# A change to a kernel

A Trainium2 kernel in raw Bass for eight cores. Each change is traced through the code before it is run; then its result is given, and at the end why.

## The inputs

From the reference program:

~~~python
kernel_name = 'mk_seq_postln_d1_jaxref_1024_dd55cb'
def setup_inputs(seed: int = 0):
    np.random.seed(seed)
    _w = jnp.asarray
    def _L0_attn_setup():
        import jax, jax.numpy as jnp
        import numpy as np
        B, S, HID = (2, 2048, 1024)
        NH, NKV, D = (16, 4, 64)
        SCALE = 1.0 / np.sqrt(D).astype(np.float32)
        SOFTCAP = 30.0
        WINDOW = 1024
        NEG = -1e+30
        key = jax.random.key(seed)
        kx, kq, kk, kv, ko = jax.random.split(key, 5)
        std = 0.02
        return {'x': jax.random.normal(kx, (B, S, HID), jnp.float32), 'Wq': jax.random.normal(kq, (NH * D, HID), jnp.float32) * std, 'Wk': jax.random.normal(kk, (NKV * D, HID), jnp.float32) * std, 'Wv': jax.random.normal(kv, (NKV * D, HID), jnp.float32) * std, 'Wo': jax.random.normal(ko, (HID, NH * D), jnp.float32) * std}
    _L0_attn_in = _L0_attn_setup()
    def _L0_ffn_setup():
        import jax, jax.numpy as jnp
        import numpy as np
        EPS = 1e-05
        def _quantize(W):
            gamma = jnp.mean(jnp.abs(W))
            return jnp.clip(jnp.round(W / (gamma + EPS)), -1.0, 1.0)
        key = jax.random.key(seed)
        k_x, k_w1, k_b1, k_w2, k_b2 = jax.random.split(key, 5)
        n_embd = 1024
        d_ff = 4 * n_embd
        B, S = (4, 4096)
        bound1 = 1.0 / np.sqrt(n_embd)
        bound2 = 1.0 / np.sqrt(d_ff)
        x = jax.random.normal(k_x, (B, S, n_embd), dtype=jnp.float32)
        W1 = jax.random.uniform(k_w1, (d_ff, n_embd), jnp.float32, -bound1, bound1)
        b1 = jax.random.uniform(k_b1, (d_ff,), jnp.float32, -bound1, bound1)
        W2 = jax.random.uniform(k_w2, (n_embd, d_ff), jnp.float32, -bound2, bound2)
        b2 = jax.random.uniform(k_b2, (n_embd,), jnp.float32, -bound2, bound2)
        return {'x': x, 'W1': W1, 'b1': b1, 'W2': W2, 'b2': b2}
    _L0_ffn_in = _L0_ffn_setup()
    _d = {
        "L0_attn_x": _L0_attn_in["x"],
        "L0_attn_Wq": _L0_attn_in["Wq"],
        "L0_attn_Wk": _L0_attn_in["Wk"],
        "L0_attn_Wv": _L0_attn_in["Wv"],
        "L0_attn_Wo": _L0_attn_in["Wo"],
        "L0_ffn_W1": _L0_ffn_in["W1"],
        "L0_ffn_b1": _L0_ffn_in["b1"],
        "L0_ffn_W2": _L0_ffn_in["W2"],
        "L0_ffn_b2": _L0_ffn_in["b2"],
    }
    _x0 = _d["L0_attn_x"]
    _d["L0_attn_x"] = jax.random.normal(jax.random.fold_in(jax.random.key(seed), 1), (4, 4096, 1024), dtype=_x0.dtype)
    del _x0
    return _d
~~~

## The kernel

This version passes the check below. Parts that the changes do not touch are left out, as marked.

~~~python
import numpy as np
import ml_dtypes
from contextlib import ExitStack
import concourse.bass as bass
import concourse.mybir as mybir
from concourse.bass_utils import run_bass_kernel_spmd
F32 = mybir.dt.float32
BF16 = mybir.dt.bfloat16
FP8 = mybir.dt.float8e4
AF = mybir.ActivationFunctionType
ALU = mybir.AluOpType
AX = mybir.AxisListType
NEG = -1.0e30
ROUND = 12582912.0
B, S, DM = 4, 4096, 1024
NH, NKV, HD = 16, 4, 64
WINDOW = 1024
QTOK = 2048
CTX = 3072
DCH = DM // 128
NCB = CTX // 512
NBLK = QTOK // 512
NREL = 9
CTXCH = CTX // 128
DFF = 4096
NFC = DFF // 128
EPS = 1e-5
QCNT = float(DM * DFF)
NUNIT = 32
NTILE = NUNIT * NREL
NCHUNK = NTILE // 3
NSLOT = 130
NRING = 6
NPASS = 64
NQO = 2
def spread(slots, first, per, items):
    for n, item in enumerate(items):
        slots[first + int(n / per)].append(item)
def f1_items(k):
    return [("f1", k, fc) for fc in range(NFC)]
def f2_items(k, lo, hi):
    return [("f2", k, dc * 4 + q) for dc in range(lo, hi) for q in range(4)]
def wo_items(k):
    return [("wo", k, hc) for hc in range(DCH)]
def k_item(cb, p):
    return ("k", cb, p)
def v_items(cb):
    return [("v", cb, 0), ("v", cb, 1)]
def q_items(cb, half):
    return [("q", cb, half * 4 + j) for j in range(4)]
def unit(u):
    blk, rest = divmod(u, 8)
    p, j = divmod(rest, 4)
    return blk, p, blk * 4 + j
PROLOGUE = (q_items(2, 0) + [("k", 0, 0), ("s", 0, 0), ("s", 1, 0)] + v_items(0)
            + [("s", 2, 0), ("s", 3, 0), ("k", 1, 0), ("s", 4, 0)])
SQRT_OF = {("st1", 0): 0, ("st1", 1): 1, ("st2", 0): 2, ("st1", 2): 3, ("st2", 1): 4,
           ("st1", 3): 5, ("st2", 2): 6, ("st2", 3): 7}
COST = {"gamma": 1.25, "cast1": 0.5, "center": 0.8, "rstd1": 3.4, "norm1": 0.8, "scale1": 0.8, "clip": 0.8}
ROOM = (2.6, 3.8, 1.3)
EARLY = ("norm1",)
def plan():
    fill = [[] for _ in range(NSLOT)]
    spread(fill, 0, 2, [k_item(2, 0)] + v_items(1) + v_items(2))
    spread(fill, 3, 1.63,
           [k_item(0, 1), k_item(1, 1), k_item(2, 1)] + q_items(2, 1)
           + [k_item(3, 0)] + v_items(3) + q_items(3, 0) + [k_item(3, 1)]
# ... lines 68 to 75 left out
    for dc in range(1, 4):
        first += wo_items(1)[3 * dc - 3:3 * dc] + f2_items(0, dc, dc + 1)
    first += f2_items(0, 4, 5) + [("st1", 1, 0), ("st1", 1, 1)] + f2_items(0, 5, 8)
    spread(fill, 51, 2.25, first)
    spread(fill, 70, 3.3,
           f1_items(1)[:6] + [("st2", 0, 0), ("st2", 0, 1)] + f1_items(1)[6:]
           + f2_items(1, 0, 1) + wo_items(2) + f2_items(1, 1, 4)
           + [("st1", 2, 0), ("st1", 2, 1)] + f2_items(1, 4, 8))
    late = (f1_items(2)[:6] + [("st2", 1, 0), ("st2", 1, 1)] + f1_items(2)[6:]
            + f2_items(2, 0, 1) + wo_items(3) + f2_items(2, 1, 4)
            + [("st1", 3, 0), ("st1", 3, 1)] + f2_items(2, 4, 8)
            + f1_items(3)[:6] + [("st2", 2, 0), ("st2", 2, 1)] + f1_items(3)[6:]
            + f2_items(3, 0, 8) + [("st2", 3, 0), ("st2", 3, 1)])
    spread(fill, 93, 4, late)
    where = {item: c for c in range(NSLOT) for item in fill[c]}
    aux = [[] for _ in range(NSLOT)]
    used = [0.0] * NSLOT
    def pack(first, tasks, over=0.0):
        c = first
        for task in tasks:
            while used[c] + COST[task[0]] > ROOM[c % 3] + over and c < NSLOT - 1:
                c += 1
            aux[c].append(task)
            used[c] += COST[task[0]]
    sqrt_at, square_at = {}, {}
    for k in range(NBLK):
# ... lines 102 to 105 left out
        if k == 0:
            pack(c, [("center", k, dc) for dc in range(DCH)], 4.0)
        sqrt_at[c + 1] = SQRT_OF[("st1", k)]
        pack(c + 1, [("rstd1", k, 0)], 4.0)
        pack(c + 2, [("norm1", k, dc) for dc in range(DCH)], 2.2)
        assert all(("norm1", k, dc) not in aux[n] for dc in range(DCH)
                   for n in range(where[("f1", k, 0)], NSLOT))
        if k == 0:
            pack(where[("f1", k, 0)], [("scale1", k, dc) for dc in range(DCH)])
        c = where[("st2", k, 1)] + (1 if k < 3 else 0)
        sqrt_at[c] = SQRT_OF[("st2", k)]
        aux[c + (1 if k < 3 else 0)].append(("rstd2", k, 0))
    pack(2, [("gamma", i, 0) for i in range(32)])
    aux[19].append(("thr", 0, 0))
    for n, i in enumerate(range(32, NPASS)):
        pack(20 + n * 4 // 5, [("gamma", i, 0)], 1.3)
    assert all(("gamma", 31, 0) not in aux[c] for c in range(19, NSLOT))
    assert all(("gamma", 63, 0) not in aux[c] for c in range(46, NSLOT))
    aux[46].append(("thr", 1, 0))
    for n, i in enumerate(range(32, NPASS)):
        pack(47 + n // 2, [("clip", i, 0)], 0.5)
    return fill, aux, sqrt_at, square_at
FILL, AUX, SQRT_AT, SQUARE_AT = plan()
WHERE = {item: c for c in range(NSLOT) for item in FILL[c]}
AUX_AT = {task: c for c in range(NSLOT) for task in AUX[c]}
def group_table():
    groups, scalar_n, vector_n = {}, 0, 0
    order = [(item, "v") for item in PROLOGUE if item[0] != "s"]
    for c in range(NSLOT):
        for pos, item in enumerate(FILL[c]):
            few = len(FILL[c]) < 3
            order.append((item, "s" if item[0] == "f1" and pos in (0, 2) and not few else "v"))
    n = 0
    for item, who in order:
        if item[0] == "f2" and item[2] % 4:
            groups[item] = groups[(item[0], item[1], item[2] // 4 * 4)]
            continue
        if who == "s":
            scalar_n += 1
            groups[item] = (n, "s", scalar_n)
        else:
            vector_n += 1
            groups[item] = (n, "v", vector_n)
        n += 1
    return groups
GROUP = group_table()
BY_INDEX = {v[0]: v for v in GROUP.values()}
def tile_table():
    tiles, last = {}, []
    for c in range(NSLOT):
        for kind, k, j in FILL[c]:
            if kind == "wo":
                key = ("wo", k, j)
            elif kind == "f1":
                key = ("f1", k, j // 2)
            elif kind == "f2":
                key = ("f2", k, j // 2)
            else:
                continue
            if key not in tiles:
                tiles[key] = len(last)
                last.append(0)
            last[tiles[key]] = GROUP[(kind, k, j)][0]
    return tiles, last
TILES, TILE_LAST = tile_table()
QUANT_AT = ([20 + n * 5 // 6 for n in range(32)] + [47 + n * 3 // 5 for n in range(32)])
def sync_order():
    at = {GROUP[item][0]: c for item, c in WHERE.items()}
    free = max(WHERE[("k", 5, 1)], WHERE[("q", 5, 3)]) + 1
    loads = []
    for i in range(NPASS):
        loads.append((AUX_AT[("gamma", i - 4, 0)] if i >= 4 else -1, "gamma", i, 0))
        loads.append((QUANT_AT[max(i - 3, 0)], "quant", i, 0))
    for (kind, k, t), m in TILES.items():
        key = at[TILE_LAST[m - NRING]] if m >= NRING else free
        if k == 0 and kind != "wo":
            key = max(key, QUANT_AT[(0 if kind == "f1" else 32) + 2 * t + 1] + 1)
        loads.append((key, kind, k, t))
    loads.append((AUX_AT[("gamma", NPASS - 1, 0)] + 1, "x", 1, 0))
    loads.append((WHERE[("wo", 2, 0)] - 2, "x", 2, 0))
    loads.append((WHERE[("wo", 3, 0)] - 2, "x", 3, 0))
    return sorted(loads, key=lambda load: load[0])
SEMS = ("consts", "xf0", "xf1", "xcast", "lds", "vrl", "bl", "gwk", "gwv", "gwq0", "gwq1", "xb0", "xb1", "xb2", "xb3", "wos",
        "qin0", "qin1", "qin2", "qin3", "q1red", "gpart", "thr", "vch",
        "qld0", "qld1", "qld2", "q2cmp", "qout0", "qout1", "xc", "xn", "xc2", "sq1", "qclip",
        "score", "tanh", "expd", "pv", "normd", "g", "ga", "gd",
        "w0", "w1", "w2", "w3", "w4", "w5", "xl0", "xl1",
        "cast1", "cast2", "var", "sqd", "rs1", "rs2", "x2b", "gch", "ln2o", "ln2v", "ost0", "ost1", "ost3")
def build_nc():
    nc = bass.Bass("TRN2", target_bir_lowering=False)
    xP = nc.dram_tensor("xP", [NCB, 128, DCH * 512], F32, kind="ExternalInput").ap()
    wqP = nc.dram_tensor("wqP", [2, 128, DCH * 512], F32, kind="ExternalInput").ap()
    wkP = nc.dram_tensor("wkP", [128, DCH * 256], F32, kind="ExternalInput").ap()
    wvP = nc.dram_tensor("wvP", [128, DCH * 256], F32, kind="ExternalInput").ap()
    woP = nc.dram_tensor("woP", [DCH, 128, DCH * 128], F32, kind="ExternalInput").ap()
    w1P = nc.dram_tensor("w1P", [32, 128, 1024], F32, kind="ExternalInput").ap()
    w2P = nc.dram_tensor("w2P", [32, 128, 1024], F32, kind="ExternalInput").ap()
    b1c = nc.dram_tensor("b1c", [128, NFC], F32, kind="ExternalInput").ap()
    b2c = nc.dram_tensor("b2c", [128, DCH], F32, kind="ExternalInput").ap()
    trimask = nc.dram_tensor("trimask", [128, 1024], BF16, kind="ExternalInput").ap()
    identin = nc.dram_tensor("identin", [128, 128], BF16, kind="ExternalInput").ap()
    validrep = nc.dram_tensor("validrep", [128, CTXCH * 64], BF16, kind="ExternalInput").ap()
    outP = nc.dram_tensor("outP", [NBLK, 128, DCH * 512], F32, kind="ExternalOutput").ap()
    wob = nc.dram_tensor("wob", [DCH, 128, DCH * 128], BF16).ap()
    w1q = nc.dram_tensor("w1q", [16, 128, 2048], FP8).ap()
    w2q = nc.dram_tensor("w2q", [16, 128, 2048], FP8).ap()
    es = ExitStack()
    with es:
        sem = {name: es.enter_context(nc.semaphore(name)) for name in SEMS}
        sb = lambda name, shape, dt: es.enter_context(nc.sbuf_tensor(name, shape, dt))
        ps = lambda name, shape: es.enter_context(nc.psum_tensor(name, shape, F32))
# ... lines 217 to 220 left out
        ones_bf = sb("ones_bf", [128, 128], BF16)
# ... lines 222 to 229 left out
        KT = sb("KT", [128, 2 * CTX], BF16)
        Vv = sb("Vv", [128, CTXCH * 256], BF16)
        vrep = sb("vrep", [128, CTXCH * 64], BF16)
        QT = sb("QT", [128, NBLK * DCH * 512], BF16)
        QT_r = QT[:].rearrange("p (b c q) -> p b c q", b=NBLK, c=DCH)
# ... lines 235 to 239 left out
        rstd1 = sb("rstd1", [128, 512], F32)
        mean2 = sb("mean2", [128, 512], F32)
        rstd2 = sb("rstd2", [128, 512], F32)
        var_sb = sb("var_sb", [128, 512], F32)
# ... lines 244 to 246 left out
        with ExitStack() as early:
            sbe = lambda name, shape, dt: early.enter_context(nc.sbuf_tensor(name, shape, dt))
# ... lines 249 to 263 left out
        sq2 = sb("sq2", [128, DCH * 512], BF16)
        x2 = [x2a, x2b_t]
        ring8 = [r[:].bitcast(FP8) for r in ring]
        spsP = [ps(f"spsP{i}", [128, 1024]) for i in range(2)]
        pvO = ps("pvO", [128, 512])
        pvD = ps("pvD", [128, 512])
        gps = [ps(f"gps{i}", [128, 512]) for i in range(2)]
        xbuf_of = {2: (0, 0), 0: (1, 16), 1: (2, 16), 3: (3, 16), 4: (1, 32), 5: (2, 32)}
        def g_done(item):
            return GROUP[item][0] + 1
        def weight(tile, fc_or_dc):
            return ring8[TILES[tile] % NRING][:, fc_or_dc * 128:(fc_or_dc + 1) * 128]
        def p_sync(sync):
            def load_tile(kind, k, t):
                m = TILES[(kind, k, t)]
                if m >= NRING:
                    sync.wait_ge(sem["g"], TILE_LAST[m - NRING] + 1)
                else:
                    sync.wait_ge(sem["g"], max(g_done(("k", 5, 1)), g_done(("q", 5, 3))))
                if kind == "wo" and k == 0:
                    sync.wait_ge(sem["wos"], 16 * DCH)
                if kind == "wo":
                    dst, src = ring[m % NRING][:, :], wob[t]
                else:
                    item = t if kind == "f1" else 16 + t
                    if k == 0:
                        for n in (2 * item, 2 * item + 1):
                            sync.wait_ge(sem[f"qout{n % NQO}"], 16 * (n // NQO + 1))
                    dst, src = ring8[m % NRING][:, :], (w1q if kind == "f1" else w2q)[t]
                sync.dma_start(dst, src).then_inc(sem[f"w{m % NRING}"], 16)
            def x_load(k):
                if k >= 2:
                    sync.wait_ge(sem[f"ost{k % 2}"], 16 * (k // 2))
                if k == 1:
                    sync.wait_ge(sem["q1red"], NPASS)
                sync.dma_start(x2[k % 2][:, :], xP[k + 2]).then_inc(sem[f"xl{k % 2}"], 16)
            def gamma_load(i):
                if i >= 4:
                    sync.wait_ge(sem["q1red"], i - 3)
                src = w1P[i] if i < 32 else w2P[i - 32]
                sync.dma_start(qin[i % 4][:, :], src).then_inc(sem[f"qin{i % 4}"], 16)
            def quant_load(i):
                if i == 0:
                    sync.wait_ge(sem["q1red"], 30)
                if i >= 3:
                    sync.wait_ge(sem["q2cmp"], i - 2)
                src = w1P[i] if i < 32 else w2P[i - 32]
                sync.dma_start(qld[i % 3][:, :], src).then_inc(sem[f"qld{i % 3}"], 16)
            for h in range(2):
                c = slice(h * 2048, (h + 1) * 2048)
                sync.dma_start(x2a[:, c], xP[2][:, c]).then_inc(sem[f"xf{h}"], 16)
            sync.dma_start(id_sb[:, :], identin).then_inc(sem["lds"], 16)
            sync.dma_start(tri_sb[:, :], trimask).then_inc(sem["lds"], 16)
            sync.dma_start(b1_sb[:, :], b1c).then_inc(sem["bl"], 16)
            sync.dma_start(b2_sb[:, :], b2c).then_inc(sem["bl"], 16)
            sync.wait_ge(sem["gwk"], 16)
            sync.dma_start(vrep[:, :], validrep).then_inc(sem["vrl"], 16)
            sync.wait_ge(sem["xb2"], 16)
            for _, kind, a, b in sync_order():
                if kind == "gamma":
                    gamma_load(a)
                elif kind == "quant":
                    quant_load(a)
                elif kind == "x":
                    x_load(a)
                else:
                    load_tile(kind, a, b)
            for dc in range(DCH):
                sync.wait_ge(sem["ln2v"], dc + 1)
                sync.dma_start(outP[3][:, dc * 512:(dc + 1) * 512],
                               x2[1][:, dc * 512:(dc + 1) * 512]).then_inc(sem["ost3"], 16)
            sync.wait_ge(sem["ost0"], 16 * 2)
            sync.wait_ge(sem["ost1"], 16)
            sync.wait_ge(sem["ost3"], 16 * DCH)
        def p_gpsimd(gpsimd):
            ch = [0]
            def chain(ins):
                ins.then_inc(sem["gch"], 1)
                ch[0] += 1
                gpsimd.wait_ge(sem["gch"], ch[0])
            def xb_load(cb):
                buf, count = xbuf_of[cb]
                if cb == 4:
                    gpsimd.wait_ge(sem["g"], g_done(("k", 0, 1)))
                    gpsimd.wait_ge(sem["q1red"], 6)
                elif cb == 5:
                    gpsimd.wait_ge(sem["g"], g_done(("k", 1, 1)))
                    gpsimd.wait_ge(sem["q1red"], 14)
                gpsimd.dma_start(xb[buf][:, :], xP[cb]).then_inc(sem[f"xb{buf}"], 16)
# ... lines 353 to 382 left out
            def ln1_center(k):
                gpsimd.wait_ge(sem["gd"], GROUP[("st1", k, 0)][2])
                xk = x2[k % 2]
                for dc in range(DCH):
                    c = slice(dc * 512, (dc + 1) * 512)
                    gpsimd.tensor_tensor(xk[:, c], xk[:, c], mean1[:, :], ALU.subtract
                                         ).then_inc(sem["xc"], 1)
            def ln1_scale(k):
                xk = x2[k % 2]
                for dc in range(DCH):
                    c = slice(dc * 512, (dc + 1) * 512)
                    gpsimd.wait_ge(sem["x2b"], DCH * k + dc + 1)
                    gpsimd.tensor_tensor(xk[:, c], xk[:, c], rstd1[:, :], ALU.mult
                                         ).then_inc(sem["xn"], 1)
            def ln2_out(k):
                gpsimd.wait_ge(sem["rs2"], k + 1)
                xk = x2[k % 2]
                for dc in range(DCH):
                    c = slice(dc * 512, (dc + 1) * 512)
                    chain(gpsimd.tensor_tensor(xk[:, c], xk[:, c], mean2[:, :], ALU.subtract))
                    gpsimd.tensor_tensor(xk[:, c], xk[:, c], rstd2[:, :], ALU.mult
                                         ).then_inc(sem["ln2o"], 1)
                gpsimd.wait_ge(sem["ln2o"], (k + 1) * DCH)
                gpsimd.dma_start(outP[k], xk[:, :]).then_inc(sem[f"ost{k % 2}"], 16)
            def ln2_center(k):
                gpsimd.wait_ge(sem["gd"], GROUP[("st2", k, 0)][2])
                xk = x2[k % 2]
                for dc in range(DCH):
                    c = slice(dc * 512, (dc + 1) * 512)
                    gpsimd.tensor_tensor(xk[:, c], xk[:, c], mean2[:, :], ALU.subtract
                                         ).then_inc(sem["xc2"], 1)
            for i in range(NPASS):
                quantize(i)
            ln1_center(1)
            ln1_scale(1)
            ln2_out(0)
            ln1_center(2)
            ln1_scale(2)
            ln2_out(1)
            ln1_center(3)
            ln1_scale(3)
            ln2_out(2)
            ln2_center(3)
        def p_tensor(tensor):
            def bank(item):
                n = GROUP[item][0]
                if n >= 2:
                    _, who, count = BY_INDEX[n - 2]
                    tensor.wait_ge(sem["ga" if who == "s" else "gd"], count)
                return gps[n % 2]
            def evacuated(item):
                _, who, count = GROUP[item]
                tensor.wait_ge(sem["ga" if who == "s" else "gd"], count)
            def have_x(cb):
                buf, count = xbuf_of[cb]
                if cb != 2:
                    tensor.wait_ge(sem[f"xb{buf}"], count)
                return xb[buf]
            def tile_in(tile):
                m = TILES[tile]
                tensor.wait_ge(sem[f"w{m % NRING}"], 16 * (m // NRING + 1))
            def proj_k(cb, p):
                x = have_x(cb)
                tensor.wait_ge(sem["gwk"], 16)
                out = bank(("k", cb, p))
                for dc in range(DCH):
                    mm = tensor.matmul(out[:, :], wk_bf[:, dc * 256 + p * 128: dc * 256 + p * 128 + 128],
                                       x[:, dc * 512:(dc + 1) * 512],
                                       start=(dc == 0), stop=(dc == DCH - 1))
                mm.then_inc(sem["g"], 1)
            def proj_v(cb, h):
                x = have_x(cb)
                tensor.wait_ge(sem["gwv"], 16)
                out = bank(("v", cb, h))
                for t in range(2):
                    tc = 2 * h + t
                    for dc in range(DCH):
                        mm = tensor.matmul(out[:, t * 256:(t + 1) * 256],
                                           x[:, dc * 512 + tc * 128: dc * 512 + tc * 128 + 128],
                                           wv_bf[:, dc * 256:(dc + 1) * 256],
                                           start=(dc == 0), stop=(dc == DCH - 1))
                mm.then_inc(sem["g"], 1)
            def proj_q(cb, ch):
                x = have_x(cb)
                tensor.wait_ge(sem[f"gwq{ch // 4}"], 16)
                out = bank(("q", cb, ch))
                for dc in range(DCH):
                    if cb == 2 and ch == 0:
                        tensor.wait_ge(sem["xcast"], dc + 1)
                    c0 = dc * 512 + (ch % 4) * 128
                    mm = tensor.matmul(out[:, :], wq_h[ch // 4][:, c0:c0 + 128],
                                       x[:, dc * 512:(dc + 1) * 512],
                                       start=(dc == 0), stop=(dc == DCH - 1))
                mm.then_inc(sem["g"], 1)
            def wo(k, hc):
                tile_in(("wo", k, hc))
                if hc == 0:
                    tensor.wait_ge(sem["normd"], 8 * (k + 1))
                w = ring[TILES[("wo", k, hc)] % NRING]
                out = bank(("wo", k, hc))
                for jc in range(DCH):
                    mm = tensor.matmul(out[:, :], w[:, jc * 128:(jc + 1) * 128], QT_r[:, k, jc, :],
                                       start=(jc == 0), stop=(jc == DCH - 1))
                mm.then_inc(sem["g"], 1)
            def gamma_sums(w):
                tensor.wait_ge(sem["gpart"], w + 1)
                out = bank(("gam", w, 0))
                tensor.matmul(out[:, 0:16], ones_f32[:, :], gpart[:, w * 16:(w + 1) * 16],
                              start=True, stop=True).then_inc(sem["g"], 1)
            def stats(kind, k, which):
                if kind == "st1":
                    s = sem["cast1" if which == 0 else "sq1"]
                else:
                    s = sem["cast2"]
                sq = sq1 if kind == "st1" else sq2
                out = bank((kind, k, which))
                for dc in range(DCH):
                    tensor.wait_ge(s, DCH * k + dc + 1)
                    rhs = QT_r[:, k, dc, :] if which == 0 else sq[:, dc * 512:(dc + 1) * 512]
                    mm = tensor.matmul(out[:, :], ones_bf[:, :], rhs,
                                       start=(dc == 0), stop=(dc == DCH - 1))
                mm.then_inc(sem["g"], 1)
            def ffn1(k, fc):
                tile = ("f1", k, fc // 2)
                tile_in(tile)
                out = bank(("f1", k, fc))
                for dc in range(DCH):
                    if fc == 0:
                        tensor.wait_ge(sem["x2b"], DCH * k + dc + 1)
                    mm = tensor.matmul(out[:, :], weight(tile, (fc % 2) * 8 + dc), QT_r[:, k, dc, :],
                                       start=(dc == 0), stop=(dc == DCH - 1))
                mm.then_inc(sem["g"], 1)
            def ffn2(k, j):
                dc, q = divmod(j, 4)
# ... lines 517 to 520 left out
                    evacuated(("f1", k, NFC - 2))
                out = bank(("f2", k, dc * 4)) if q == 0 else gps[GROUP[("f2", k, j)][0] % 2]
                for i in range(8):
                    fc = q * 8 + i
                    mm = tensor.matmul(out[:, :], weight(tile, fc % 16),
                                       hT[:, fc * 512:(fc + 1) * 512],
                                       start=(fc == 0), stop=(fc == NFC - 1))
                if q == 3:
                    mm.then_inc(sem["g"], 1)
            def item(it):
                kind, k, j = it
                if kind == "k":
                    proj_k(k, j)
                elif kind == "v":
                    proj_v(k, j)
                elif kind == "q":
                    proj_q(k, j)
                elif kind == "wo":
                    wo(k, j)
                elif kind == "gam":
                    gamma_sums(k)
                elif kind == "f1":
                    ffn1(k, j)
                elif kind == "f2":
                    ffn2(k, j)
                else:
                    stats(kind, k, j)
            def scores(T):
# ... lines 549 to 567 left out
                if edge:
                    moff = 0 if t == 0 else 512
                    for par in range(2):
                        mm = tensor.matmul(out[:, par * 512:(par + 1) * 512], id_sb[:, :],
                                           tri_sb[:, moff:moff + 512], start=False, stop=True)
                mm.then_inc(sem["score"], 1)
            def pv(c):
                u, third = divmod(c, 3)
# ... lines 576 to 578 left out
                    tensor.wait_ge(sem["normd"], u)
                P = Pst[c % 2]
# ... lines 581 to 623 left out
        def p_scalar(scalar):
            def relu(it):
                _, k, fc = it
                n = GROUP[it][0]
                scalar.wait_ge(sem["bl"], 16 * 2)
                scalar.wait_ge(sem["g"], n + 1)
                scalar.activation(hT[:, fc * 512:(fc + 1) * 512], gps[n % 2][:, :], AF.Relu,
                                  bias=b1_sb[:, fc:fc + 1], scale=1.0).then_inc(sem["ga"], 1)
            def squares(k):
                for dc in range(DCH):
                    scalar.wait_ge(sem["cast1"], DCH * k + dc + 1)
                    scalar.activation(sq1[:, dc * 512:(dc + 1) * 512], QT_r[:, k, dc, :], AF.Square
                                      ).then_inc(sem["sq1"], 1)
            def sigma(n):
                scalar.wait_ge(sem["var"], n + 1)
                scalar.activation(sig_sb[:, :], var_sb[:, :], AF.Sqrt).then_inc(sem["sqd"], 1)
            def tanh(T):
                scalar.wait_ge(sem["score"], T + 1)
                if T % 3 == 0 and T >= 3:
                    scalar.wait_ge(sem["expd"], T // 3)
                scalar.activation(Tst[:, (T % 3) * 1024:(T % 3 + 1) * 1024], spsP[T % 2][:, :],
                                  AF.Tanh, scale=1.0 / 240.0).then_inc(sem["tanh"], 1)
            scalar.wait_ge(sem["consts"], 1)
            for c in range(NSLOT):
                if c < NCHUNK:
                    for T in range(3 * c, 3 * c + 3):
                        tanh(T)
                if c >= 1 and len(FILL[c - 1]) > 2 and GROUP[FILL[c - 1][2]][1] == "s":
                    relu(FILL[c - 1][2])
                if c < NCHUNK:
                    scalar.wait_ge(sem["tanh"], 3 * c + 3)
                    if c >= 2:
                        scalar.wait_ge(sem["pv"], c - 1)
                    scalar.activation(Pst[c % 2][:, :], Tst[:, :], AF.Exp, bias=cm30[:, :],
                                      scale=30.0).then_inc(sem["expd"], 1)
                if FILL[c] and GROUP[FILL[c][0]][1] == "s":
                    relu(FILL[c][0])
                if c in SQUARE_AT:
                    squares(SQUARE_AT[c])
                if c in SQRT_AT:
                    sigma(SQRT_AT[c])
        def p_vector(vector):
            ch = [0]
            def chain(ins):
                ins.then_inc(sem["vch"], 1)
                ch[0] += 1
                vector.wait_ge(sem["vch"], ch[0])
            cq = [0]
            def normalize(u):
                blk, p, qt = unit(u)
                q0 = (qt % 4) * 128
                vector.wait_ge(sem["pv"], 3 * (u + 1))
                vector.reciprocal(den_sb[:, 0:256], pvD[:, 0:256])
                chain(vector.reciprocal(den_sb[:, 256:512], pvD[:, 256:512]))
                vector.tensor_tensor(
                    QT_r[:, qt // 4, p * 4:(p + 1) * 4, q0:q0 + 128],
                    pvO[:].rearrange("p (c q) -> p c q", c=4),
                    den_sb[:].rearrange("p (c q) -> p c q", c=4), ALU.mult
                ).then_inc(sem["normd"], 1)
            def gamma_reduce(i):
                vector.wait_ge(sem[f"qin{i % 4}"], 16 * (i // 4 + 1))
                vector.tensor_reduce(
                    qred[:, (i % 32) * 8:(i % 32) * 8 + 8], qin[i % 4][:].rearrange("p (a x) -> p a x", a=8),
                    AX.X, ALU.add, apply_absolute_value=True).then_inc(sem["q1red"], 1)
            def gamma_parts(w):
                vector.wait_ge(sem["q1red"], 32 * (w + 1))
                vector.tensor_reduce(
                    gpart[:, w * 16:(w + 1) * 16],
                    qred[:, :].rearrange("p (a x) -> p a x", a=16),
                    AX.X, ALU.add).then_inc(sem["gpart"], 1)
            def thresholds(w):
                chain(vector.tensor_scalar(lim[:, w:w + 1], gsum[:, w:w + 1], 1.0 / QCNT, EPS,
                                           ALU.mult, ALU.add))
                vector.tensor_single_scalar(nlim[:, w:w + 1], lim[:, w:w + 1], -1.0, ALU.mult)
                vector.reciprocal(inv[:, w:w + 1], lim[:, w:w + 1]).then_inc(sem["thr"], 1)
            def cast1(k, dc):
                xk = x2[k % 2]
                c = slice(dc * 512, (dc + 1) * 512)
                if dc == 0:
                    vector.wait_ge(sem["gd"], GROUP[("wo", k, DCH - 1)][2])
                vector.tensor_copy(QT_r[:, k, dc, :], xk[:, c]).then_inc(sem["cast1"], 1)
            def clip(i):
                vector.wait_ge(sem[f"qld{i % 3}"], 16 * (i // 3 + 1))
                vector.tensor_scalar(qld[i % 3][:, :], qld[i % 3][:, :], lim[:, 1:2], nlim[:, 1:2],
                                     ALU.min, ALU.max).then_inc(sem["qclip"], 1)
            def center(k, dc):
                c = slice(dc * 512, (dc + 1) * 512)
                vector.tensor_tensor(x2[k % 2][:, c], x2[k % 2][:, c], mean1[:, :], ALU.subtract
                                     ).then_inc(sem["xc"], 1)
            def scale1(k, dc):
                c = slice(dc * 512, (dc + 1) * 512)
                vector.tensor_tensor(x2[k % 2][:, c], x2[k % 2][:, c], rstd1[:, :], ALU.mult
                                     ).then_inc(sem["xn"], 1)
            def cast2(k, dc):
                xk = x2[k % 2]
                c = slice(dc * 512, (dc + 1) * 512)
                vector.wait_ge(sem["gd"], GROUP[("f2", k, dc * 4)][2])
                chain(vector.tensor_copy(QT_r[:, k, dc, :], xk[:, c]))
                vector.tensor_tensor(sq2[:, c], QT_r[:, k, dc, :], QT_r[:, k, dc, :], ALU.mult
                                     ).then_inc(sem["cast2"], 1)
            def rstd_1(k):
                vector.wait_ge(sem["sqd"], SQRT_OF[("st1", k)] + 1)
                if k >= 1:
                    vector.wait_ge(sem["xn"], DCH * k)
                vector.reciprocal(rstd1[:, :], sig_sb[:, :]).then_inc(sem["rs1"], 1)
            def norm1(k, dc):
                xk = x2[k % 2]
                c = slice(dc * 512, (dc + 1) * 512)
                if dc == 0:
                    vector.wait_ge(sem["rs1"], k + 1)
                vector.wait_ge(sem["xc"], DCH * k + dc + 1)
                vector.tensor_tensor(QT_r[:, k, dc, :], xk[:, c], rstd1[:, :], ALU.mult
                                     ).then_inc(sem["x2b"], 1)
            def rstd_2(k):
                vector.wait_ge(sem["sqd"], SQRT_OF[("st2", k)] + 1)
                vector.reciprocal(rstd2[:, :], sig_sb[:, :]).then_inc(sem["rs2"], 1)
                if k < 3:
                    return
                vector.wait_ge(sem["rs2"], k + 1)
                xk = x2[k % 2]
                for dc in range(DCH):
                    c = slice(dc * 512, (dc + 1) * 512)
                    vector.wait_ge(sem["xc2"], dc + 1)
                    vector.tensor_tensor(xk[:, c], xk[:, c], rstd2[:, :], ALU.mult
                                         ).then_inc(sem["ln2v"], 1)
            def evacuate(it):
                kind, k, j = it
                n = GROUP[it][0]
                src = gps[n % 2]
                if kind == "f2" and j % 4 != 3:
                    return
                vector.wait_ge(sem["g"], n + 1)
                if kind == "k":
                    vector.tensor_copy(KT[:, j * CTX + k * 512: j * CTX + k * 512 + 512], src[:, :]
                                       ).then_inc(sem["gd"], 1)
                elif kind == "v":
                    vector.tensor_copy(Vv[:, (k * 4 + 2 * j) * 256: (k * 4 + 2 * j) * 256 + 512],
                                       src[:, :]).then_inc(sem["gd"], 1)
                elif kind == "q":
                    vector.tensor_copy(QT_r[:, k - 2, j, :], src[:, :]).then_inc(sem["gd"], 1)
                elif kind == "wo":
                    if j == 0 and k >= 1:
                        vector.wait_ge(sem[f"xl{k % 2}"], 16 * ((k + 1) // 2))
                    xs = x2[k % 2][:, j * 512:(j + 1) * 512]
                    vector.tensor_tensor(xs, src[:, :], xs, ALU.add).then_inc(sem["gd"], 1)
                elif kind == "gam":
                    vector.tensor_reduce(
                        gsum[:, k:k + 1], src[:, 0:16], AX.X, ALU.add).then_inc(sem["gd"], 1)
                    vector.wait_ge(sem["gd"], GROUP[it][2])
                elif kind == "f1":
                    vector.wait_ge(sem["bl"], 16 * 2)
                    vector.tensor_scalar(hT[:, j * 512:(j + 1) * 512], src[:, :],
                                         b1_sb[:, j:j + 1], 0.0, ALU.add, ALU.max
                                         ).then_inc(sem["gd"], 1)
                elif kind == "f2":
                    dc = j // 4
                    xs = x2[k % 2][:, dc * 512:(dc + 1) * 512]
                    vector.wait_ge(sem["xn"], DCH * k + dc + 1)
                    vector.scalar_tensor_tensor(xs, src[:, :], b2_sb[:, dc:dc + 1], xs,
                                                ALU.add, ALU.add).then_inc(sem["gd"], 1)
                    cast2(k, dc)
                else:
                    mean = mean1 if kind == "st1" else mean2
                    if j == 0:
                        if kind == "st2" and k >= 1:
                            vector.wait_ge(sem["ln2o"], DCH * k)
                        vector.tensor_single_scalar(mean[:, :], src[:, :], 1.0 / DM, ALU.mult
                                                    ).then_inc(sem["gd"], 1)
                        vector.wait_ge(sem["gd"], GROUP[it][2])
                    else:
                        m = SQRT_OF[(kind, k)]
                        if m >= 1:
                            vector.wait_ge(sem["rs1"], sum(1 for key, o in SQRT_OF.items()
                                                           if o < m and key[0] == "st1"))
                            vector.wait_ge(sem["rs2"], sum(1 for key, o in SQRT_OF.items()
                                                           if o < m and key[0] == "st2"))
                        chain(vector.tensor_tensor(var_sb[:, :], mean[:, :], mean[:, :], ALU.mult))
                        vector.scalar_tensor_tensor(var_sb[:, :], src[:, :], 1.0 / DM, var_sb[:, :],
                                                    ALU.mult, ALU.subtract).then_inc(sem["gd"], 1)
                        vector.wait_ge(sem["gd"], GROUP[it][2])
                        vector.tensor_scalar(var_sb[:, :], var_sb[:, :], 0.0, EPS, ALU.max, ALU.add
                                             ).then_inc(sem["var"], 1)
            def side_work(task):
                kind, k, j = task
                if kind == "gamma":
                    gamma_reduce(k)
                elif kind == "thr":
                    thresholds(k)
                elif kind == "rstd1":
                    rstd_1(k)
                elif kind == "cast1":
                    cast1(k, j)
                elif kind == "norm1":
                    norm1(k, j)
                elif kind == "center":
                    center(k, j)
                elif kind == "scale1":
                    scale1(k, j)
                elif kind == "clip":
                    clip(k)
                else:
                    rstd_2(k)
# ... lines 826 to 834 left out
                    evacuate(it)
            for c in range(NSLOT):
                for w in range(2):
                    if ("gam", w, 0) in FILL[c]:
                        gamma_parts(w)
                for task in AUX[c]:
                    if task[0] in EARLY:
                        side_work(task)
                for it in FILL[c][:2]:
                    if GROUP[it][1] == "v":
                        evacuate(it)
                first = 1 if c % 3 == 2 and AUX[c] and AUX[c][0][0] == "gamma" else 0
                for task in AUX[c][:first]:
                    side_work(task)
                if c % 3 == 2 and c < NCHUNK:
                    normalize(c // 3)
                for it in FILL[c][2:]:
                    if GROUP[it][1] == "v":
                        evacuate(it)
                for task in AUX[c][first:]:
                    if task[0] not in EARLY:
                        side_work(task)
        with nc.Block() as blk:
            blk.sync(p_sync)
            blk.gpsimd(p_gpsimd)
            blk.tensor(p_tensor)
            blk.vector(p_vector)
            blk.scalar(p_scalar)
    return nc
_NC = None
def _get_nc():
    global _NC
    if _NC is None:
        _NC = build_nc()
    return _NC
def _rows(a, lead):
    return a.reshape(lead, 128, -1).transpose(1, 0, 2)
def _host_inputs(inputs):
# ... lines 873 to 901 left out
    trim = np.ascontiguousarray(
        np.concatenate([np.tile(m0, (1, 4)), np.tile(m8, (1, 4))],
# ... lines 904 to 927 left out
def kernel(**inputs):
    nc = _get_nc()
    in_maps = _host_inputs(inputs)
    res = run_bass_kernel_spmd(nc, in_maps, core_ids=list(range(8)))
    out = np.empty((B, S, DM), dtype=np.float32)
    for c in range(8):
        b, h = c // 2, c % 2
        o = res.results[c]["outP"].reshape(NBLK, 128, DCH, 512)
        out[b, h * QTOK:(h + 1) * QTOK, :] = o.transpose(0, 3, 2, 1).reshape(QTOK, DM)
    return out
~~~

## The check

Each version is built for the chip and then run in the instruction-level simulator with its race detector on. The run must end, and the outputs must be finite and agree with the reference within bounds. A version can fail by a data race, a semaphore race, a deadlock, NaN or inf, wrong values, a read of memory that it has not written, or a refusal by the build. The simulator fills memory that was never written with NaN and refuses most reads of bytes that still belong to an earlier tile.

## Change 1, to the kernel above

~~~diff
--- before.py
+++ after.py
@@ -29,10 +29,11 @@
 NUNIT = 32
 NTILE = NUNIT * NREL
 NCHUNK = NTILE // 3
-NSLOT = 130
+NSLOT = 133
 NRING = 6
 NPASS = 64
 NQO = 2
+POOL_LAST = 5
 def spread(slots, first, per, items):
     for n, item in enumerate(items):
         slots[first + int(n / per)].append(item)
@@ -55,7 +56,7 @@
 PROLOGUE = (q_items(2, 0) + [("k", 0, 0), ("s", 0, 0), ("s", 1, 0)] + v_items(0)
             + [("s", 2, 0), ("s", 3, 0), ("k", 1, 0), ("s", 4, 0)])
 SQRT_OF = {("st1", 0): 0, ("st1", 1): 1, ("st2", 0): 2, ("st1", 2): 3, ("st2", 1): 4,
-           ("st1", 3): 5, ("st2", 2): 6, ("st2", 3): 7}
+           ("st1", 3): 5, ("st2", 2): 6}
 COST = {"gamma": 1.25, "cast1": 0.5, "center": 0.8, "rstd1": 3.4, "norm1": 0.8, "scale1": 0.8, "clip": 0.8}
 ROOM = (2.6, 3.8, 1.3)
 EARLY = ("norm1",)
@@ -85,7 +86,10 @@
             + f2_items(2, 0, 1) + wo_items(3) + f2_items(2, 1, 4)
             + [("st1", 3, 0), ("st1", 3, 1)] + f2_items(2, 4, 8)
             + f1_items(3)[:6] + [("st2", 2, 0), ("st2", 2, 1)] + f1_items(3)[6:]
-            + f2_items(3, 0, 8) + [("st2", 3, 0), ("st2", 3, 1)])
+            + f2_items(3, 0, 1))
+    for dc in range(1, DCH):
+        late += f2_items(3, dc, dc + 1) + [("last", 3, dc - 1)]
+    late += [("last", 3, DCH - 1)]
     spread(fill, 93, 4, late)
     where = {item: c for c in range(NSLOT) for item in fill[c]}
     aux = [[] for _ in range(NSLOT)]
@@ -112,9 +116,10 @@
                    for n in range(where[("f1", k, 0)], NSLOT))
         if k == 0:
             pack(where[("f1", k, 0)], [("scale1", k, dc) for dc in range(DCH)])
-        c = where[("st2", k, 1)] + (1 if k < 3 else 0)
-        sqrt_at[c] = SQRT_OF[("st2", k)]
-        aux[c + (1 if k < 3 else 0)].append(("rstd2", k, 0))
+        if k < 3:
+            c = where[("st2", k, 1)] + 1
+            sqrt_at[c] = SQRT_OF[("st2", k)]
+            aux[c + 1].append(("rstd2", k, 0))
     pack(2, [("gamma", i, 0) for i in range(32)])
     aux[19].append(("thr", 0, 0))
     for n, i in enumerate(range(32, NPASS)):
@@ -137,6 +142,8 @@
             order.append((item, "s" if item[0] == "f1" and pos in (0, 2) and not few else "v"))
     n = 0
     for item, who in order:
+        if item[0] == "last":
+            continue
         if item[0] == "f2" and item[2] % 4:
             groups[item] = groups[(item[0], item[1], item[2] // 4 * 4)]
             continue
@@ -170,7 +177,7 @@
 TILES, TILE_LAST = tile_table()
 QUANT_AT = ([20 + n * 5 // 6 for n in range(32)] + [47 + n * 3 // 5 for n in range(32)])
 def sync_order():
-    at = {GROUP[item][0]: c for item, c in WHERE.items()}
+    at = {GROUP[item][0]: c for item, c in WHERE.items() if item in GROUP}
     free = max(WHERE[("k", 5, 1)], WHERE[("q", 5, 3)]) + 1
     loads = []
     for i in range(NPASS):
@@ -190,7 +197,7 @@
         "qld0", "qld1", "qld2", "q2cmp", "qout0", "qout1", "xc", "xn", "xc2", "sq1", "qclip",
         "score", "tanh", "expd", "pv", "normd", "g", "ga", "gd",
         "w0", "w1", "w2", "w3", "w4", "w5", "xl0", "xl1",
-        "cast1", "cast2", "var", "sqd", "rs1", "rs2", "x2b", "gch", "ln2o", "ln2v", "ost0", "ost1", "ost3")
+        "cast1", "cast2", "var", "sqd", "rs1", "rs2", "x2b", "gch", "ln2o", "ln2v", "lsum", "lsq", "lmean", "lvar", "lsd", "ost0", "ost1", "ost3", "ost4")
 def build_nc():
     nc = bass.Bass("TRN2", target_bir_lowering=False)
     xP = nc.dram_tensor("xP", [NCB, 128, DCH * 512], F32, kind="ExternalInput").ap()
@@ -328,13 +335,14 @@
                     x_load(a)
                 else:
                     load_tile(kind, a, b)
-            for dc in range(DCH):
+            for dc in range(0, DCH, 2):
                 sync.wait_ge(sem["ln2v"], dc + 1)
                 sync.dma_start(outP[3][:, dc * 512:(dc + 1) * 512],
                                x2[1][:, dc * 512:(dc + 1) * 512]).then_inc(sem["ost3"], 16)
             sync.wait_ge(sem["ost0"], 16 * 2)
             sync.wait_ge(sem["ost1"], 16)
-            sync.wait_ge(sem["ost3"], 16 * DCH)
+            sync.wait_ge(sem["ost3"], 16 * DCH // 2)
+            sync.wait_ge(sem["ost4"], 16 * DCH // 2)
         def p_gpsimd(gpsimd):
             ch = [0]
             def chain(ins):
@@ -404,10 +412,10 @@
                                          ).then_inc(sem["ln2o"], 1)
                 gpsimd.wait_ge(sem["ln2o"], (k + 1) * DCH)
                 gpsimd.dma_start(outP[k], xk[:, :]).then_inc(sem[f"ost{k % 2}"], 16)
-            def ln2_center(k):
-                gpsimd.wait_ge(sem["gd"], GROUP[("st2", k, 0)][2])
-                xk = x2[k % 2]
-                for dc in range(DCH):
+            def last_center():
+                gpsimd.wait_ge(sem["lmean"], 1)
+                xk = x2[1]
+                for dc in range(POOL_LAST):
                     c = slice(dc * 512, (dc + 1) * 512)
                     gpsimd.tensor_tensor(xk[:, c], xk[:, c], mean2[:, :], ALU.subtract
                                          ).then_inc(sem["xc2"], 1)
@@ -422,7 +430,7 @@
             ln1_center(3)
             ln1_scale(3)
             ln2_out(2)
-            ln2_center(3)
+            last_center()
         def p_tensor(tensor):
             def bank(item):
                 n = GROUP[item][0]
@@ -527,9 +535,24 @@
                                        start=(fc == 0), stop=(fc == NFC - 1))
                 if q == 3:
                     mm.then_inc(sem["g"], 1)
+            def last_stats(dc):
+                c = slice(dc * 512, (dc + 1) * 512)
+                if dc == 0:
+                    tensor.wait_ge(sem["normd"], NUNIT)
+                tensor.wait_ge(sem["cast2"], DCH * 3 + dc + 1)
+                mm = tensor.matmul(pvO[:, :], ones_bf[:, :], QT_r[:, 3, dc, :],
+                                   start=(dc == 0), stop=(dc == DCH - 1))
+                if dc == DCH - 1:
+                    mm.then_inc(sem["lsum"], 1)
+                mm = tensor.matmul(pvD[:, :], ones_bf[:, :], sq2[:, c],
+                                   start=(dc == 0), stop=(dc == DCH - 1))
+                if dc == DCH - 1:
+                    mm.then_inc(sem["lsq"], 1)
             def item(it):
                 kind, k, j = it
-                if kind == "k":
+                if kind == "last":
+                    last_stats(j)
+                elif kind == "k":
                     proj_k(k, j)
                 elif kind == "v":
                     proj_v(k, j)
@@ -648,7 +671,7 @@
                 if c < NCHUNK:
                     for T in range(3 * c, 3 * c + 3):
                         tanh(T)
-                if c >= 1 and len(FILL[c - 1]) > 2 and GROUP[FILL[c - 1][2]][1] == "s":
+                if c >= 1 and len(FILL[c - 1]) > 2 and FILL[c - 1][2][0] == "f1" and GROUP[FILL[c - 1][2]][1] == "s":
                     relu(FILL[c - 1][2])
                 if c < NCHUNK:
                     scalar.wait_ge(sem["tanh"], 3 * c + 3)
@@ -656,12 +679,20 @@
                         scalar.wait_ge(sem["pv"], c - 1)
                     scalar.activation(Pst[c % 2][:, :], Tst[:, :], AF.Exp, bias=cm30[:, :],
                                       scale=30.0).then_inc(sem["expd"], 1)
-                if FILL[c] and GROUP[FILL[c][0]][1] == "s":
+                if FILL[c] and FILL[c][0][0] == "f1" and GROUP[FILL[c][0]][1] == "s":
                     relu(FILL[c][0])
                 if c in SQUARE_AT:
                     squares(SQUARE_AT[c])
                 if c in SQRT_AT:
                     sigma(SQRT_AT[c])
+            scalar.wait_ge(sem["rs2"], 3)
+            scalar.wait_ge(sem["xn"], DCH * 4)
+            scalar.wait_ge(sem["lvar"], 1)
+            scalar.activation(rstd1[:, :], var_sb[:, :], AF.Sqrt).then_inc(sem["lsd"], 1)
+            for dc in range(1, DCH, 2):
+                scalar.wait_ge(sem["ln2v"], dc + 1)
+                scalar.dma_start(outP[3][:, dc * 512:(dc + 1) * 512],
+                                 x2[1][:, dc * 512:(dc + 1) * 512]).then_inc(sem["ost4"], 16)
         def p_vector(vector):
             ch = [0]
             def chain(ins):
@@ -737,17 +768,40 @@
             def rstd_2(k):
                 vector.wait_ge(sem["sqd"], SQRT_OF[("st2", k)] + 1)
                 vector.reciprocal(rstd2[:, :], sig_sb[:, :]).then_inc(sem["rs2"], 1)
-                if k < 3:
-                    return
-                vector.wait_ge(sem["rs2"], k + 1)
-                xk = x2[k % 2]
+            def last_norm():
+                xk = x2[1]
+                def center_last(dc):
+                    c = slice(dc * 512, (dc + 1) * 512)
+                    vector.tensor_tensor(xk[:, c], xk[:, c], mean2[:, :], ALU.subtract
+                                         ).then_inc(sem["vch"], 1)
+                    ch[0] += 1
+                vector.wait_ge(sem["ln2o"], DCH * 3)
+                vector.wait_ge(sem["lsum"], 1)
+                vector.tensor_single_scalar(mean2[:, :], pvO[:, :], 1.0 / DM, ALU.mult
+                                            ).then_inc(sem["lmean"], 1)
+                vector.wait_ge(sem["lmean"], 1)
+                chain(vector.tensor_tensor(var_sb[:, :], mean2[:, :], mean2[:, :], ALU.mult))
+                vector.wait_ge(sem["lsq"], 1)
+                chain(vector.scalar_tensor_tensor(var_sb[:, :], pvD[:, :], 1.0 / DM, var_sb[:, :],
+                                                  ALU.mult, ALU.subtract))
+                vector.tensor_scalar(var_sb[:, :], var_sb[:, :], 0.0, EPS, ALU.max, ALU.add
+                                     ).then_inc(sem["lvar"], 1)
+                center_last(POOL_LAST)
+                vector.wait_ge(sem["lsd"], 1)
+                chain(vector.reciprocal(rstd2[:, :], rstd1[:, :]))
+                for dc in range(POOL_LAST + 1, DCH):
+                    center_last(dc)
+                vector.wait_ge(sem["vch"], ch[0])
                 for dc in range(DCH):
                     c = slice(dc * 512, (dc + 1) * 512)
-                    vector.wait_ge(sem["xc2"], dc + 1)
+                    if dc < POOL_LAST:
+                        vector.wait_ge(sem["xc2"], dc + 1)
                     vector.tensor_tensor(xk[:, c], xk[:, c], rstd2[:, :], ALU.mult
                                          ).then_inc(sem["ln2v"], 1)
             def evacuate(it):
                 kind, k, j = it
+                if kind == "last":
+                    return
                 n = GROUP[it][0]
                 src = gps[n % 2]
                 if kind == "f2" and j % 4 != 3:
@@ -841,7 +895,7 @@
                     if task[0] in EARLY:
                         side_work(task)
                 for it in FILL[c][:2]:
-                    if GROUP[it][1] == "v":
+                    if it[0] == "last" or GROUP[it][1] == "v":
                         evacuate(it)
                 first = 1 if c % 3 == 2 and AUX[c] and AUX[c][0][0] == "gamma" else 0
                 for task in AUX[c][:first]:
@@ -849,11 +903,12 @@
                 if c % 3 == 2 and c < NCHUNK:
                     normalize(c // 3)
                 for it in FILL[c][2:]:
-                    if GROUP[it][1] == "v":
+                    if it[0] == "last" or GROUP[it][1] == "v":
                         evacuate(it)
                 for task in AUX[c][first:]:
                     if task[0] not in EARLY:
                         side_work(task)
+            last_norm()
         with nc.Block() as blk:
             blk.sync(p_sync)
             blk.gpsimd(p_gpsimd)
~~~

### Trace

**Step 1. Hunks in order.**
- `NSLOT` 130→133; `POOL_LAST = 5`.
- `SQRT_OF` loses `("st2", 3)`.
- `late`: `f2_items(3, 0, 8)` and the two `st2` items become f2 groups interleaved with `("last", 3, dc)`.
- `plan`: no sqrt and no `rstd2` for block 3.
- `group_table` skips "last"; `sync_order` filters on `GROUP`.
- `SEMS` gains lsum, lsq, lmean, lvar, lsd and ost4.
- sync stores even chunks of `outP[3]`; scalar stores the odd ones.
- gpsimd: `last_center` handles chunks 0–4 (x2[1], mean2, xc2).
- tensor: `last_stats` accumulates in pvO and pvD.
- scalar: guards on "f1", a Sqrt into rstd1, and the odd stores.
- vector: `last_norm`, an early return for "last", and changed loop guards.

**Step 2. Do the slots hold the new list?** The part before the loop has 32+2+4+8+12+2+16+32+2+4 = 114 items. The loop adds 7·5 = 35 and the tail 1, so there are 150. The last index is 149, at slot 93 + 37 = 130, below 133. Slot 130 holds n = 148 and 149. The f1 items come before the altered region, so their positions and their "s"/"v" owners stay.

**Step 3. Does a missing key stop the build?** "last" has no `GROUP` entry. `tile_table` reaches `continue`; `sync_order` filters; both scalar lookups test for "f1" first; both vector loops test `it[0] == "last"` first, and `evacuate` returns before `GROUP[it][0]`. `item` dispatches "last" first. `SQRT_OF[("st2", 3)]` is read only by a block-3 st2 evacuation or `rstd_2(3)`, and neither is scheduled. The rest of the tensor slot loop is left out.

**Step 4. Group numbering.** Skipping "last" does not advance `n`, so g, gd and gps parity stay contiguous. An f2 group still increments g once at q == 3. Tile reuse waits `TILE_LAST[m - NRING] + 1`, which such an increment meets.

**Step 5. Are pvO and pvD free at `last_stats(0)`?** Attention ends at slot 95 (`NCHUNK` = 96), with normalize(31) there. Dc 0 first executes about n = 118, slot 122. `tensor.wait_ge(sem["normd"], NUNIT)` asks 32, one increment per unit for 32 units. The pvD reads precede the pvO multiply that carries normd, since `chain` waits the second reciprocal and the first is ahead of it on a strict FIFO. PSUM totals 4+1+1+2 = 8 banks, and these two are separate from gps.

**Step 6. Accumulation across interleaved matmuls.** Trips dc = 0, 3 and 7: start is true, false, false; stop is false, false, true. Between them only gps banks are written by f2. The Trainium skill's PSUM page says `first_mm` clears only the bank it targets, so an f2 start does not disturb pvO or pvD. The open groups sit in two different banks.

**Step 7. Operands of `last_stats`.** `cast2(3, dc)` copies to `QT_r[:, 3, dc, :]` (chained), then writes sq2 with `.then_inc(sem["cast2"], 1)`. Blocks 0–2 give 24; dc 0 waits 25, dc 3 waits 28, dc 7 waits 32. The copy is complete when the counted square issues.

Does cast2 overwrite sq2 while the block-2 statistics read it? It follows the g wait for the block-3 f2 group, issued on PE after those statistics, and matmuls complete in program order. QT block 3 was last read by f1(3), also earlier on PE.

**Step 8. Can PE and vector wait on each other?** `("last", 3, 0)` stands after the four f2 items of dc 1. It needs vector to evacuate f2(3,0), whose g was raised before. That evacuation also needs xn from gpsimd `ln1_scale(3)`, which depends on x2b from `norm1`, earlier on vector. At the tail, `last(7)` needs cast2 of dc 7, from evacuation of the already issued f2 group. No later PE item is needed, so no cycle exists here.

**Step 9. Is mean2 or rstd2 overwritten while ln2_out(2) reads it?** `vector.wait_ge(sem["ln2o"], DCH * 3)` asks 24, and three blocks give 8 each. It stands before the mean2 write. Gpsimd's `ln2_out(2)` needs rs2 = 3, from `rstd_2(2)`, earlier in the vector loop. `last_center` follows it and waits lmean, so it cannot block ln2o.

**Step 10. The removed st2(3) waits.** The evacuation waited on rs1 and rs2 before var_sb was rewritten. Now var_sb is written after `rstd_2(2)`, which waited `sqd` ≥ 7, the completion of `sigma(6)`, the final earlier reader on Scalar. With the `ln2o` wait of step 9, which follows `rs2` = 3 and so the reciprocal of `rstd_2(2)`, that closes the var_sb hazard.

**Step 11. Variance chain.** mean2 from pvO, lmean waited; product chained; lsq waited; `scalar_tensor_tensor` takes one PSUM input and is chained; then the clamp plus EPS raises lvar. Vector may read pvO while PE finishes pvD, but those are different banks.

**Step 12. rstd1 as the sqrt buffer.** Scalar waits rs2 ≥ 3, `xn` ≥ 32 and lvar. Xn gets 8 from vector `scale1` and 24 from gpsimd, so 32 needs all. The gpsimd scaling of block 3 itself waited x2b to 32, so the `norm1` readers of rstd1 are finished too. Vector's `lsd` wait orders its reciprocal after the write.

**Step 13. vch bookkeeping.** `center_last(5)` raises vch and `ch[0]` without waiting. The reciprocal's chain then waits the total including it. Chunks 6 and 7 add two, and `vector.wait_ge(sem["vch"], ch[0])` covers both. All increments come from vector, and each wait asks for every one issued.

**Step 14. x2[1] between two engines.** Pool centers 0–4, vector 5–7: disjoint. Every f2 add completed before lmean, because `cast2` waited gd for each and chained its copy. Vector multiplies chunks 0–4 only after xc2 1…5.

**Step 15. Stores.** Sync waits ln2v 1, 3, 5, 7; scalar waits 2, 4, 6, 8. Each pair covers one disjoint chunk. Four stores each give 64, and `16 * DCH // 2` is 64 for ost3 and ost4. The Trainium skill's DMA page allows plain copies from the ACT queue.

**Step 16. Weighing.** No fault follows. The riskiest new access is Scalar's Sqrt into rstd1, closed by `scalar.wait_ge(sem["xn"], DCH * 4)`; next is the reuse of pvO and pvD, closed by the normd wait at 32. The left-out tensor loop stays a small residual. The version should pass.

Verdict before the run: it passes the check (chance of passing: 90 in 100).

### Result

The version passed the check. It also gave the right result on a Trainium2 chip.

## Why change 1 passed

A near version failed with a data race:

~~~text
PsumBankConflict: PSUM bank conflict (core 0): DVE READ(pvO) and the earlier Activation READ(pvO) both use PSUM bank 4, partitions 0-31, and nothing orders them: the earlier instruction is Activation instruction #476 and engine DVE is only synchronized with Activation instructions through #475.
Prior Instruction I-10003 : ACT Activation out=[dt.float32@var_sb_set:[[512, 128], [1, 512]]] in=[dt.float32@pvO_set:[[512, 128], [1, 512]], 0, 0.0009765625, 0] func=ActivationFunctionType.Square  update:S[lmsq]++1
[cut]
~~~

From that version to this one:

~~~diff
--- before.py
+++ after.py
@@ -198,5 +198,5 @@
         "score", "tanh", "expd", "pv", "normd", "g", "ga", "gd",
         "w0", "w1", "w2", "w3", "w4", "w5", "xl0", "xl1",
-        "cast1", "cast2", "var", "sqd", "rs1", "rs2", "x2b", "gch", "ln2o", "ln2v", "lsum", "lsq", "lmean", "lmsq", "lvar", "lsd", "ost0", "ost1", "ost3", "ost4")
+        "cast1", "cast2", "var", "sqd", "rs1", "rs2", "x2b", "gch", "ln2o", "ln2v", "lsum", "lsq", "lmean", "lvar", "lsd", "ost0", "ost1", "ost3", "ost4")
 def build_nc():
     nc = bass.Bass("TRN2", target_bir_lowering=False)
@@ -688,7 +688,4 @@
             scalar.wait_ge(sem["rs2"], 3)
             scalar.wait_ge(sem["xn"], DCH * 4)
-            scalar.wait_ge(sem["lsum"], 1)
-            scalar.activation(var_sb[:, :], pvO[:, :], AF.Square, scale=1.0 / DM
-                              ).then_inc(sem["lmsq"], 1)
             scalar.wait_ge(sem["lvar"], 1)
             scalar.activation(rstd1[:, :], var_sb[:, :], AF.Sqrt).then_inc(sem["lsd"], 1)
@@ -783,11 +780,11 @@
                 vector.tensor_single_scalar(mean2[:, :], pvO[:, :], 1.0 / DM, ALU.mult
                                             ).then_inc(sem["lmean"], 1)
+                vector.wait_ge(sem["lmean"], 1)
+                chain(vector.tensor_tensor(var_sb[:, :], mean2[:, :], mean2[:, :], ALU.mult))
                 vector.wait_ge(sem["lsq"], 1)
-                vector.wait_ge(sem["lmsq"], 1)
                 chain(vector.scalar_tensor_tensor(var_sb[:, :], pvD[:, :], 1.0 / DM, var_sb[:, :],
                                                   ALU.mult, ALU.subtract))
                 vector.tensor_scalar(var_sb[:, :], var_sb[:, :], 0.0, EPS, ALU.max, ALU.add
                                      ).then_inc(sem["lvar"], 1)
-                vector.wait_ge(sem["lmean"], 1)
                 center_last(POOL_LAST)
                 vector.wait_ge(sem["lsd"], 1)
~~~

The easiest place to break this tail is bank sharing: two engines must not touch `pvO` at once, even for reads. Here `vector.tensor_single_scalar(mean2[:, :], pvO[:, :], 1.0 / DM, ALU.mult)` is the only access to `pvO` after the last `lsum` matmul. The square is formed from SBUF by `chain(vector.tensor_tensor(var_sb[:, :], mean2[:, :], mean2[:, :], ALU.mult))`.

The near version let Scalar run `AF.Square` on `pvO` after the same `lsum` wait that releases Vector's mean. Its `lmsq` wait stood after Vector's read, so neither read waited for the other. The message names Activation I-10003 and a DVE read of `pvO`, bank 4; the line for the DVE instruction is cut, but it must be the `mean2` one, since every `normalize` read of `pvO` comes before the `normd` count that the PE awaits before it can raise `lsum`. The rule is in the message and in the Trainium skill's PSUM page: two engines on one bank and quadrant collide, reads included. The page reports `PSUM_COLLISION` and wrong data for such reads; no chip run of the near version is shown.

Other reuse is ordered too: `tensor.wait_ge(sem["normd"], NUNIT)` frees `pvO` and `pvD` from attention, and the mean, clamp and square root pass through `lmean`, `lvar` and `lsd`.

The trace in hindsight. Steps 5, 6 and 11 decide the case: `normd` at 32 frees both banks, the open groups use separate banks, and Vector's `pvO` read is followed by a product made from `mean2`. The counts hold on recount: 150 items ending in slot 130, `cast2` waits 25 to 32, `xn` 32, and 64 for each of `ost3` and `ost4`. One line of step 1 is too broad: `plan` still places the `st1` square root of block 3 and drops only its `st2` square root and `rstd2`, as the diff and the remaining `("st1", 3): 5` show. Nothing later rests on that line. The trace never asked whether a second engine could read `pvO`, the risk the near run exposes, though the code it described has none. Steps 3 and 16 leave the unprinted tensor loop open; the pass settles for the simulator that it issues the new items.

To carry over. When a reduction tail moves into a reused PSUM bank, list every engine that accesses that bank after the final matmul, reads included. A semaphore shared by two readers releases both and does not order them against each other.
